# A change to a kernel

A Trainium2 kernel in raw Bass for eight cores. Each change is traced through the code before it is run; then its result is given, and at the end why.

## The inputs

From the reference program:

~~~python
kernel_name = 'mk_macaron_d1_jaxref_1024_bb3f45'
def setup_inputs(seed: int = 0):
    np.random.seed(seed)
    _w = jnp.asarray
    def _L0_attn_setup():
        import jax, jax.numpy as jnp
        import numpy as np
        B, S, E, H = (4, 4096, 1024, 16)
        D = E // H
        def _xavier(key, out_f, in_f):
            lim = float(np.sqrt(6.0 / (in_f + out_f)))
            return jax.random.uniform(key, (out_f, in_f), jnp.float32, -lim, lim)
        def _feature_map(t):
            return jax.nn.elu(t) + 1.0
        key = jax.random.key(seed)
        ks = jax.random.split(key, 9)
        x = jax.random.normal(ks[0], (B, S, E), jnp.float32)
        Wq = _xavier(ks[1], E, E)
        Wk = _xavier(ks[2], E, E)
        Wv = _xavier(ks[3], E, E)
        Wo = _xavier(ks[4], E, E)
        bq = jnp.zeros((E,), jnp.float32)
        bk = jnp.zeros((E,), jnp.float32)
        bv = jnp.zeros((E,), jnp.float32)
        bo = jnp.zeros((E,), jnp.float32)
        return {'x': x, 'Wq': Wq, 'bq': bq, 'Wk': Wk, 'bk': bk, 'Wv': Wv, 'bv': bv, 'Wo': Wo, 'bo': bo}
    _L0_attn_in = _L0_attn_setup()
    def _L0_ffn_setup():
        import jax, jax.numpy as jnp
        import numpy as np
        DIM = 1024
        MOE_HID = 512
        SHARED_HID = 2048
        N_EXPERTS = 16
        TOP_K = 2
        NORM_TOPK_PROB = True
        key = jax.random.key(seed)
        ks = jax.random.split(key, 9)
        s = 0.02
        x = jax.random.normal(ks[0], (2, 1024, DIM), dtype=jnp.float32)
        Wg = jax.random.normal(ks[1], (N_EXPERTS, DIM), dtype=jnp.float32) * s
        We_gate = jax.random.normal(ks[2], (N_EXPERTS, MOE_HID, DIM), dtype=jnp.float32) * s
        We_up = jax.random.normal(ks[3], (N_EXPERTS, MOE_HID, DIM), dtype=jnp.float32) * s
        We_down = jax.random.normal(ks[4], (N_EXPERTS, DIM, MOE_HID), dtype=jnp.float32) * s
        Ws_gate = jax.random.normal(ks[5], (SHARED_HID, DIM), dtype=jnp.float32) * s
        Ws_up = jax.random.normal(ks[6], (SHARED_HID, DIM), dtype=jnp.float32) * s
        Ws_down = jax.random.normal(ks[7], (DIM, SHARED_HID), dtype=jnp.float32) * s
        Wsg = jax.random.normal(ks[8], (1, DIM), dtype=jnp.float32) * s
        return {'x': x, 'Wg': Wg, 'We_gate': We_gate, 'We_up': We_up, 'We_down': We_down, 'Ws_gate': Ws_gate, 'Ws_up': Ws_up, 'Ws_down': Ws_down, 'Wsg': Wsg}
    _L0_ffn_in = _L0_ffn_setup()
    _d = {
        "L0_attn_x": _L0_attn_in["x"],
        "L0_attn_Wq": _L0_attn_in["Wq"],
        "L0_attn_bq": _L0_attn_in["bq"],
        "L0_attn_Wk": _L0_attn_in["Wk"],
        "L0_attn_bk": _L0_attn_in["bk"],
        "L0_attn_Wv": _L0_attn_in["Wv"],
        "L0_attn_bv": _L0_attn_in["bv"],
        "L0_attn_Wo": _L0_attn_in["Wo"],
        "L0_attn_bo": _L0_attn_in["bo"],
        "L0_ffn_Wg": _L0_ffn_in["Wg"],
        "L0_ffn_We_gate": _L0_ffn_in["We_gate"],
        "L0_ffn_We_up": _L0_ffn_in["We_up"],
        "L0_ffn_We_down": _L0_ffn_in["We_down"],
        "L0_ffn_Ws_gate": _L0_ffn_in["Ws_gate"],
        "L0_ffn_Ws_up": _L0_ffn_in["Ws_up"],
        "L0_ffn_Ws_down": _L0_ffn_in["Ws_down"],
        "L0_ffn_Wsg": _L0_ffn_in["Wsg"],
    }
    _x0 = _d["L0_attn_x"]
    _d["L0_attn_x"] = jax.random.normal(jax.random.fold_in(jax.random.key(seed), 1), (8, 2048, 1024), dtype=_x0.dtype)
    del _x0
    return _d
~~~

## The kernel

This version passes the check below. Parts that the changes do not touch are left out, as marked.

~~~python
import numpy as np
from contextlib import ExitStack
import concourse.bass as bass
import concourse.mybir as mybir
from concourse.bass_utils import run_bass_kernel_spmd
F32 = mybir.dt.float32
BF16 = mybir.dt.bfloat16
I32 = mybir.dt.int32
AF = mybir.ActivationFunctionType
ALU = mybir.AluOpType
AX = mybir.AxisListType
D = 1024
T = 2048
KC = D // 128
NCH = T // 128
# ... lines 16 to 34 left out
def build():
# ... lines 36 to 54 left out
    x1_d = nc.dram_tensor("x1_d", [T, D], F32)
    x2_d = nc.dram_tensor("x2_d", [T, D], F32)
    R1 = 16512
    R2 = R1 + 65536
    W3 = R2 + 32768
    SS = W3 + 73728
    WK = SS + 16384
    def at(name, off, shape, dtype=F32):
        return nc.alloc_sbuf_tensor_at(name, shape, dtype, offset=off)
    hsh = at("hsh", R1, [128, 16, T], BF16)
    xnTa = at("xnTa", R1, [128, KC, T], BF16)
    xn_tok = at("xn_tok", R1 + 32768, [128, NCH, D], BF16)
# ... lines 67 to 69 left out
    wgt = [at(f"wgt{l}", W3 + 24576 * l, [128, 4096], BF16) for l in range(LANES)]
    wup = [at(f"wup{l}", W3 + 24576 * l + 8192, [128, 4096], BF16) for l in range(LANES)]
    wdn = [at(f"wdn{l}", W3 + 24576 * l + 16384, [128, 4096], BF16) for l in range(LANES)]
    xin6 = [at(f"xin6_{i}", W3 + 49152 + 4096 * i, [128, D]) for i in range(6)]
    wv = at("wv", W3, [128, KC, D], BF16)
    wq = at("wq", W3 + 16384, [128, KC, D], BF16)
    bkb = at("bkb", W3 + 32768, [128, D])
    bvb = at("bvb", W3 + 36864, [128, D])
    Kacc = at("Kacc", W3 + 40960, [128, D])
    bob = at("bob", W3 + 45056, [128, D])
# ... lines 80 to 86 stand in the diff
    ss = [at(f"ss{i}", SS + 4096 * i, [128, 2048], BF16) for i in range(4)]
    wk = at("wk", SS, [128, KC, D], BF16)
    ysb = [at(f"ysb{i}", WK + 4096 * i, [128, D]) for i in range(2)]
    hT = [at(f"hT{i}", WK + 8192 + 1024 * i, [128, 512], BF16) for i in range(2)]
    ht = at("ht", WK + 10240, [128, 512], BF16)
    sg = at("sg", WK + 11264, [128, 512], BF16)
    xgT = [at(f"xgT{i}", WK + 12288 + 2048 * i, [128, KC, 128], BF16) for i in range(2)]
    xg = [at(f"xg{i}", WK + 16384 + 2048 * i, [128, D], BF16) for i in range(2)]
    ssg = at("ssg", WK + 20480, [128, 512], BF16)
    zt = at("zt", WK + 16384, [128, D], BF16)
    rL = at("rL", WK, [128, 17 * 16])
    rA = at("rA", WK + 1088, [128, 256])
    rB = at("rB", WK + 2112, [128, 256])
    oh1 = at("oh1", WK + 3136, [128, 256])
    oh2 = at("oh2", WK + 4160, [128, 256])
    rM = at("rM", WK + 5184, [128, 272], BF16)
    rk = at("rk", WK + 5728, [128, 272])
    rT = at("rT", WK + 6816, [128, 256])
    cmp = at("cmp", WK + 7840, [128, 768])
    m1 = at("m1", WK + 10912, [128, 16])
    m2 = at("m2", WK + 10976, [128, 16])
    mx = at("mx", WK + 11040, [128, 16])
    nb = at("nb", WK + 11104, [128, 16])
    be = at("be", WK + 11168, [128, 16])
    bs = at("bs", WK + 11232, [128, 16])
    eb = at("eb", WK + 11296, [128, 48])
    same = at("same", WK + 11488, [128, 48])
    posf = at("posf", WK + 11680, [128, 32])
    xn1 = [at(f"xn1_{i}", WK + 2048 * i, [128, D], BF16) for i in range(2)]
    kshi = at("kshi", WK, [128, D], BF16)
    kslo = at("kslo", WK + 2048, [128, D], BF16)
    kt = [at(f"kt{i}", WK + 4096 + 2048 * i, [128, 512]) for i in range(2)]
    kr = [at(f"kr{i}", WK + 8192 + 1024 * i, [128, 512], BF16) for i in range(2)]
    ke = [at(f"ke{i}", WK + 10240 + 1024 * i, [128, 512], BF16) for i in range(2)]
    Ksb = [at(f"Ksb{i}", WK + 12288 + 2048 * i, [128, D], BF16) for i in range(2)]
    Vsb = [at(f"Vsb{i}", WK + 16384 + 2048 * i, [128, D], BF16) for i in range(2)]
    dsb = at("dsb", WK + 16384, [16, 512])
    rbf = at("rbf", WK + 18432, [16, 512], BF16)
    ksmat = at("ksmat", WK + 19456, [128, KC, 16], BF16)
    CO = WK + 21504
# ... lines 127 to 143 left out
    mv = at("mv", CO + 2336, [128, NCH, 2])
    ve = at("ve", CO + 2464, [128, NCH])
    rs = at("rs", CO + 2528, [128, NCH])
    st = [at(f"st{i}", CO + 2592 + 64 * i, [128, 2, 6]) for i in range(2)]
    bq = at("bq", CO + 2720, [128, KC])
    nbq = at("nbq", CO + 2752, [128, KC])
    with ExitStack() as ctx:
        pb = [ctx.enter_context(nc.psum_tensor(f"pb{i}", [128, 512], F32)) for i in range(8)]
        xtb = pb[2][:, :].bitcast(BF16)
        htb = pb[3][:, :].bitcast(BF16)
        def sem(name):
            return ctx.enter_context(nc.semaphore(name))
        def sems(name, n):
            return [sem(f"{name}{i}") for i in range(n)]
        d_wg, d_sc, d_z, d_bq, d_bo = sem("d_wg"), sem("d_sc"), sem("d_z"), sem("d_bq"), sem("d_bo")
        d_ss, d_gt, d_up, d_dn = sems("d_ss", 4), sems("d_gt", 3), sems("d_up", 3), sems("d_dn", 3)
# ... lines 160 to 166 stand in the diff
        s_nx, s_xt, s_xe = sem("s_nx"), sem("s_xt"), sem("s_xe")
        s_lg, s_rt, s_rk = sem("s_lg"), sem("s_rt"), sem("s_rk")
        s_bx, s_bxe, s_g, s_u, s_sl = sem("s_bx"), sem("s_bxe"), sem("s_g"), sem("s_u"), sem("s_sl")
        s_h, s_ht, s_hte, s_d = sem("s_h"), sem("s_ht"), sem("s_hte"), sem("s_d")
        s_y0, s_y1 = sem("s_y0"), sem("s_y1")
        s_sg, s_su, s_ssl, s_hs, s_sd = sem("s_sg"), sem("s_su"), sem("s_ssl"), sem("s_hs"), sem("s_sd")
        s_ex, s_scr, s_xa, s_xb, s_x1 = sem("s_ex"), sem("s_scr"), sem("s_xa"), sem("s_xb"), sem("s_x1")
        s_k, s_kt, s_kr, s_kn, s_ke, s_kf = sem("s_k"), sem("s_kt"), sem("s_kr"), sem("s_kn"), sem("s_ke"), sem("s_kf")
        s_v, s_vv, s_kv, s_ka, s_khl = sem("s_v"), sem("s_vv"), sem("s_kv"), sem("s_ka"), sem("s_khl")
        s_ks, s_ksm, s_kvt, s_m, s_ma, s_md = sem("s_ks"), sem("s_ksm"), sem("s_kvt"), sem("s_m"), sem("s_ma"), sem("s_md")
        s_q, s_qr, s_qn, s_qe, s_qf = sem("s_q"), sem("s_qr"), sem("s_qn"), sem("s_qe"), sem("s_qf")
        s_den, s_da, s_rbf, s_r, s_qz = sem("s_den"), sem("s_da"), sem("s_rbf"), sem("s_r"), sem("s_qz")
        s_o, s_xo, s_x2 = sem("s_o"), sem("s_xo"), sem("s_x2")
        block = ctx.enter_context(nc.Block())
        def wait(e, s, v):
            if v > 0:
                e.wait_ge(s, v)
        def half(ap, n):
            return ap[:, n * 512:(n + 1) * 512]
        def ch(c):
            return slice(c * 128, (c + 1) * 128)
# ... lines 188 to 195 left out
        def _(e):
            def xt(n, c):
                i = n * 16 + c
                src = xn1[c % 2] if n == 1 else xn_tok[:, c, :]
                e.wait_ge(s_nx, i + 1)
                wait(e, s_xe, i)
                if n == 0 and c == 0:
                    e.wait_ge(s_c, 9)
                if n == 1 and c == 0:
                    e.wait_ge(s_bxe, NSLOT)
                for kc in range(KC):
                    m = e.transpose(xtb[:, ch(kc)], src[:, ch(kc)], identb[:, :])
                m.then_inc(s_xt, 1)
            def lg(f, c):
# ... lines 210 to 214 left out
                for kc in range(KC):
                    m = e.matmul(pb[3][:, c * 17:c * 17 + 17], xnT[:, kc, ch(c)], wg[:, kc, :],
                                 start=(kc == 0), stop=(kc == KC - 1))
                m.then_inc(s_lg, 1)
            def rank(f):
                e.wait_ge(s_rt, f * NRT + 16)
                if f == 1:
                    e.wait_ge(s_x2, 32)
                e.matmul(pb[4][:, 0:272], trib[:, :], rM[:, :], start=True, stop=False)
                for c in range(NCH):
                    m = e.matmul(bass.AP(pb[4], (c + 1) * 16, [[512, 128], [16, 16 - c], [1, 16]]), onesb[:, :],
                                 bass.AP(rM, c * 16, [[272, 128], [0, 16 - c], [1, 16]]),
                                 start=False, stop=(c == NCH - 1))
                m.then_inc(s_rk, 1)
            def shared(f, s):
# ... lines 230 to 232 left out
                wait(e, s_ssl, u)
                if u == 64:
                    e.wait_ge(s_da, 4)
                    e.wait_ge(s_qz, 32)
                for kc in range(KC):
                    m = e.matmul(pb[6][:, :], ss[j % 4][:, ch(kc)], xnT[:, kc, t * 512:(t + 1) * 512],
                                 start=(kc == 0), stop=(kc == KC - 1))
                m.then_inc(s_sg, 1)
                wait(e, s_hs, u)
                for kc in range(KC):
                    m = e.matmul(pb[7][:, :], ss[j % 4][:, ch(8 + kc)], xnT[:, kc, t * 512:(t + 1) * 512],
                                 start=(kc == 0), stop=(kc == KC - 1))
                m.then_inc(s_su, 1)
            def bxt(f, p):
                g = f * NSLOT + p
                e.wait_ge(d_xg[p % 2], 16 * (f * 24 + p // 2 + 1))
                wait(e, s_bxe, g)
                if p == 0:
                    e.wait_ge(s_xe, LNF[f] * 16 + 16)
                for kc in range(KC):
                    m = e.transpose(xtb[:, ch(kc)], xg[p % 2][:, ch(kc)], identb[:, :])
                m.then_inc(s_bx, 1)
            def gate_up(f, p):
# ... lines 256 to 259 left out
                wait(e, s_sl, g)
                if f and p == 0:
                    e.wait_ge(s_qn, 32)
                for kc in range(KC):
                    m = e.matmul(pb[0][:, :], xgT[p % 2][:, kc, :], half(wgt[l], kc),
# ... lines 265 to 267 left out
                wait(e, s_h, g)
                for kc in range(KC):
                    m = e.matmul(pb[1][:, :], xgT[p % 2][:, kc, :], half(wup[l], kc),
                                 start=(kc == 0), stop=(kc == KC - 1))
                m.then_inc(s_u, 1)
            def down(f, p):
# ... lines 274 to 279 left out
                wait(e, s_y0, g)
                for n in range(2):
                    if n == 1:
                        wait(e, s_y1, g)
                    for hc in range(4):
                        m = e.matmul(pb[4 + n][:, :], hT[p % 2][:, ch(hc)],
# ... lines 286 to 288 left out
            def hid_t(f, p):
                g = f * NSLOT + p
                e.wait_ge(s_h, g + 1)
                wait(e, s_hte, g)
                if p == 0:
                    e.wait_ge(s_rt, f * NRT + 1)
                for hc in range(4):
                    m = e.transpose(htb[:, ch(hc)], ht[:, ch(hc)], identb[:, :])
                m.then_inc(s_ht, 1)
            def blocks(f):
# ... lines 299 to 301 left out
                for p in range(NSLOT):
# ... lines 303 to 310 left out
                    if p == NSLOT - 1:
                        sh_down(f, 0)
# ... lines 313 to 315 left out
            def sh_down(f, c):
                b = sd_bank(f, c)
                if c == 0:
                    e.wait_ge(d_wsd, 16 * (f + 1))
                    e.wait_ge(s_hs, 64 * (f + 1))
                elif c == 1:
                    e.wait_ge(s_y0, NSLOT * (f + 1))
                    e.wait_ge(s_y1, NSLOT * (f + 1))
                else:
                    e.wait_ge(s_x1, 2 * c if f == 0 else 32 + 2 * (c - 1))
                for n in range(2):
                    for hc in range(16):
                        m = e.matmul(pb[b + n][:, :], hsh[:, hc, ch(c)],
                                     wsd[:, hc * 1024 + n * 512:hc * 1024 + n * 512 + 512],
                                     start=(hc == 0), stop=(hc == 15))
                    m.then_inc(s_sd, 1)
            def keys(c):
# ... lines 333 to 337 left out
                for n in range(2):
                    wait(e, s_kt, 2 * (c - 1) + n + 1)
                    for kc in range(KC):
                        m = e.matmul(pb[n][:, :], xnTa[:, kc, ch(c)], half(wk[:, kc, :], n),
                                     start=(kc == 0), stop=(kc == KC - 1))
                    m.then_inc(s_k, 1)
            def values(c):
# ... lines 345 to 347 left out
                for n in range(2):
                    wait(e, s_vv, 2 * (c - 1) + n + 1)
                    for kc in range(KC):
                        m = e.matmul(pb[6 + n][:, :], xnTa[:, kc, ch(c)], half(wv[:, kc, :], n),
                                     start=(kc == 0), stop=(kc == KC - 1))
                    m.then_inc(s_v, 1)
            def kv(c):
                e.wait_ge(s_kf, 2 * c + 2)
                e.wait_ge(s_vv, 2 * c + 2)
                if c == 0:
                    e.wait_ge(s_hte, NSLOT)
                for h in range(16):
                    p0, col = 64 * (h % 2), 64 * (h // 2)
                    m = e.matmul(pb[3][p0:p0 + 64, col:col + 64], Vsb[c % 2][:, h * 64:(h + 1) * 64],
                                 Ksb[c % 2][:, h * 64:(h + 1) * 64],
# ... lines 363 to 377 stand in the diff
                    e.wait_ge(d_wq, 16)
                if q < 2:
                    e.wait_ge(s_kt, 32)
                wait(e, s_qn, q - 1)
                if qc == 0:
                    e.wait_ge(s_xe, 16 + 4 * t + 4)
                for kc in range(KC):
                    m = e.matmul(pb[q % 2][:, :], wq[:, kc, ch(qc)], xnTa[:, kc, t * 512:(t + 1) * 512],
                                 start=(kc == 0), stop=(kc == KC - 1))
                m.then_inc(s_q, 1)
            def ksum():
                e.wait_ge(s_khl, 2)
                e.wait_ge(s_vv, 32)
                for kc in range(KC):
                    e.matmul(pb[6][:, kc:kc + 1], kshi[:, ch(kc)], onesb[:, 0:1], start=True, stop=False)
                    m = e.matmul(pb[6][:, kc:kc + 1], kslo[:, ch(kc)], onesb[:, 0:1], start=False, stop=True)
                m.then_inc(s_ks, 1)
            def kv_out():
                e.wait_ge(s_kvt, 2)
                e.wait_ge(d_wo, 16)
                e.wait_ge(s_x1, 32)
                for kc in range(KC):
                    for n in range(2):
                        wait(e, s_ma if n == 0 else s_md, kc)
                        e.matmul(pb[4 + n][:, :], KVTbd[:, kc, :], half(wo[:, kc, :], n),
                                 start=True, stop=True).then_inc(s_m, 1)
# ... lines 404 to 410 stand in the diff
                m.then_inc(s_den, 1)
# ... lines 412 to 422 stand in the diff
                    e.wait_ge(s_qz, 8 * t + 8)
                if c == 0:
                    e.wait_ge(s_ma, 8)
                    e.wait_ge(s_md, 8)
                else:
                    e.wait_ge(s_x2, 2 * (c - 1) + n + 1)
                for kc in range(KC):
# ... lines 430 to 436 stand in the diff
                        if (cc, n) == (2, 0):
                            xt(2, 4 * t)
                        if (cc, n) == (3, 0):
                            lg(1, 4 * t)
                            xt(2, 4 * t + 1)
# ... lines 442 to 448 stand in the diff
                    if qc >= 2:
                        recip_rows(t - 1, qc - 2)
                    if t >= 2:
                        if qc == 0:
                            xt(2, 4 * t - 6)
                        if qc == 2:
                            lg(1, 4 * t - 6)
                            xt(2, 4 * t - 5)
# ... lines 457 to 469 stand in the diff
                    if i:
                        lg(0, 4 * t + i - 1)
                lg(0, 4 * t + 3)
                for i in range(4 if t < 3 else 2):
                    shared(0, 4 * t + i)
            rank(0)
            blocks(0)
            keys_values()
            for qc in range(KC):
                query(0, qc)
            ksum()
# ... lines 481 to 491 stand in the diff
                    if (cc, n) == (0, 0):
                        xt(2, 10)
                    if (cc, n) == (0, 1):
                        lg(1, 10)
                    if (cc, n) == (1, 0):
                        xt(2, 11)
                    if (cc, n) == (1, 1):
                        lg(1, 11)
                    if (cc, n) == (2, 0):
                        xt(2, 12)
                    if (cc, n) == (3, 0):
                        lg(1, 12)
                        xt(2, 13)
            shared(1, 0)
            lg(1, 13)
            xt(2, 14)
            shared(1, 1)
            lg(1, 14)
            xt(2, 15)
# ... lines 511 to 516 left out
            for c in range(1, NCH):
                sh_down(1, c)
        @block.scalar
        def _(e):
            def evac(n, c):
# ... lines 522 to 528 left out
                e.activation(dst[:, :, ch(c)], xtb.rearrange("p (k q) -> p k q", q=128), AF.Copy).then_inc(s_xe, 1)
            def s_silu(f, s):
                u = f * 64 + s
                e.wait_ge(s_sg, u + 1)
                wait(e, s_hs, u)
                e.activation(ssg[:, :], pb[6][:, :], AF.Silu).then_inc(s_ssl, 1)
            def blocks(f):
# ... lines 536 to 538 left out
                for p in range(-1, NSLOT + 1):
                    g = f * NSLOT + p
                    if 0 <= p < NSLOT:
                        e.wait_ge(s_g, g + 1)
                        wait(e, s_h, g)
                        e.activation(sg[:, :], pb[0][:, :], AF.Silu).then_inc(s_sl, 1)
                    if p + 1 < NSLOT:
                        e.wait_ge(s_bx, g + 2)
                        wait(e, s_u, g)
                        e.activation(xgT[(p + 1) % 2][:, :, :], xtb.rearrange("p (k q) -> p k q", q=128),
                                     AF.Copy).then_inc(s_bxe, 1)
                    if p >= 1:
                        e.wait_ge(s_d, 2 * (g - 1) + 1)
                        wait(e, d_ys[(p - 1) % 2], 16 * (f * 24 + (p - 1) // 2))
                        e.activation(half(ysb[(p - 1) % 2], 0), pb[4][:, :], AF.Copy).then_inc(s_y0, 1)
# ... lines 554 to 556 left out
                wait(e, s_scr, 8 * f)
                e.activation(ex[:, 0:16], dl[:, :], AF.Exp).then_inc(s_ex, 1)
                e.activation(ex[:, 16:32], l16[:, :], AF.Exp, scale=-1.0).then_inc(s_ex, 1)
            def key_map(c):
                for n in range(2):
                    i = 2 * c + n
                    e.wait_ge(s_kt, i + 1)
                    wait(e, s_kf, i - 1)
# ... lines 565 to 569 left out
            def query_map(t, qc):
# ... lines 571 to 576 left out
                wait(e, s_qf, q - 1)
                e.activation(kr[q % 2][:, :], pb[q % 2][:, :], AF.Relu, bias=bq[:, qc:qc + 1]).then_inc(s_qr, 1)
                wait(e, s_qe, q - 1)
# ... lines 580 to 594 left out
            for c in range(NCH):
# ... lines 596 to 617 left out
            evac(2, 14)
            s_silu(1, 1)
            evac(2, 15)
            s_silu(1, 2)
            s_silu(1, 3)
            s_silu(1, 4)
            blocks(1)
        @block.vector
# ... lines 626 to 636 stand in the diff
            def norm(n, c, src):
                i = n * 16 + c
                e.wait_ge(s_rs, i + 1)
                if n == 1:
                    if c == 0:
                        e.wait_ge(d_ys[0], 16 * 24)
                        e.wait_ge(d_ys[1], 16 * 24)
                    if c >= 2:
                        e.wait_ge(s_xt, 16 + c - 1)
                    dst = xn1[c % 2][:, :]
                else:
                    dst = xn_tok[:, c, :]
                    if n == 2 and c == 0:
                        e.wait_ge(s_sd, 32)
                e.tensor_scalar(dst, src[:, :], mv[:, c, 0:1], rs[:, c:c + 1],
                                op0=ALU.subtract, op1=ALU.mult).then_inc(s_nx, 1)
# ... lines 653 to 662 left out
            def route(f):
                b = f * NRT
                e.wait_ge(s_lg, f * 16 + 16)
                if f == 1:
                    e.wait_ge(s_qe, 32)
                    e.wait_ge(s_qf, 32)
                    e.wait_ge(s_r, 32)
                    e.wait_ge(s_den, 4)
                    e.wait_ge(s_ks, 1)
# ... lines 672 to 677 stand in the diff
                    for l in range(LANES):
                        e.wait_ge(d_gt[l], 16 * STEPS)
                        e.wait_ge(d_up[l], 16 * STEPS)
                        e.wait_ge(d_dn[l], 16 * STEPS)
                else:
                    e.wait_ge(s_c, 9)
                L3 = bass.AP(rL, 0, [[272, 128], [17, 16], [1, 16]])
                e.tensor_copy(rL[:, :], pb[3][:, 0:272]).then_inc(s_rt, 1)
# ... lines 686 to 691 left out
                e.tensor_tensor(v3(rB, 16, 16), v3(rA, 16, 16), over_c(iotaD, 16, 16),
                                op=ALU.mult).then_inc(s_rt, 1)
# ... lines 694 to 699 left out
                e.scalar_tensor_tensor(v3(rA, 16, 16), v3(oh1, 16, 16), -BIG, L3,
                                       op0=ALU.mult, op1=ALU.add).then_inc(s_rt, 1)
# ... lines 702 to 708 left out
                e.tensor_tensor(v3(rT, 16, 16), v3(rB, 16, 16), over_c(iotaD, 16, 16),
                                op=ALU.mult).then_inc(s_rt, 1)
# ... lines 711 to 717 left out
                e.tensor_tensor(rM[:, 0:256], oh1[:, :], oh2[:, :], op=ALU.add).then_inc(s_rt, 1)
# ... lines 719 to 726 left out
                e.tensor_reduce(nb[:, :], v3(cmp, 16, 16), axis=AX.X, op=ALU.add).then_inc(s_rt, 1)
                e.wait_ge(s_rt, b + 19)
                e.tensor_tensor_scan(be[:, :], nb[:, :], nb[:, :], 0.0, op0=ALU.add,
# ... lines 730 to 733 left out
                e.scalar_tensor_tensor(v3(rT, 16, 16), over_c(bs, 16, 16), 128.0,
                                       bass.AP(rk, 0, [[272, 128], [16, 16], [1, 16]]),
                                       op0=ALU.mult, op1=ALU.add).then_inc(s_rt, 1)
                e.wait_ge(s_rt, b + 22)
                e.tensor_tensor(rA[:, :], oh1[:, :], rT[:, :], op=ALU.mult).then_inc(s_rt, 1)
                e.tensor_tensor(rB[:, :], oh2[:, :], rT[:, :], op=ALU.mult).then_inc(s_rt, 1)
                e.wait_ge(s_rt, b + 23)
                e.tensor_reduce(posf[:, 0:16], v3(rA, 16, 16), axis=AX.X, op=ALU.add).then_inc(s_rt, 1)
                e.wait_ge(s_rt, b + 24)
                e.tensor_reduce(posf[:, 16:32], v3(rB, 16, 16), axis=AX.X, op=ALU.add).then_inc(s_rt, 1)
# ... lines 744 to 748 left out
                e.tensor_reduce(eb[:, :], v3(cmp, 48, 16), axis=AX.X, op=ALU.add).then_inc(s_rt, 1)
# ... lines 750 to 755 left out
                e.tensor_scalar(eb[:, :], eb[:, :], 128.0, iotaP[:, 0:1], op0=ALU.mult,
                                op1=ALU.add).then_inc(s_rt, 1)
                e.wait_ge(s_rt, b + 33)
                e.scalar_tensor_tensor(eb[:, :], same[:, :], SKIP, eb[:, :], op0=ALU.mult,
                                       op1=ALU.add).then_inc(s_rt, 1)
                e.wait_ge(s_rt, b + 34)
                e.tensor_copy(idx[:, :], eb[:, :]).then_inc(s_rt, 1)
            def blocks(f):
# ... lines 764 to 766 left out
                for p in range(NSLOT + 1):
                    g = f * NSLOT + p
                    if p < NSLOT:
                        e.wait_ge(s_sl, g + 1)
                        e.wait_ge(s_u, g + 1)
                        wait(e, s_ht, g)
                        e.tensor_mul(ht[:, :], sg[:, :], pb[1][:, :]).then_inc(s_h, 1)
                    if p >= 1:
                        e.wait_ge(s_d, 2 * (g - 1) + 2)
                        wait(e, d_ys[(p - 1) % 2], 16 * (f * 24 + (p - 1) // 2))
                        e.tensor_copy(half(ysb[(p - 1) % 2], 1), pb[5][:, :]).then_inc(s_y1, 1)
                    if p < NSLOT:
                        e.wait_ge(s_ht, g + 1)
                        wait(e, s_d, 2 * (g - 1))
# ... lines 781 to 783 left out
            def scores(f):
# ... lines 785 to 788 left out
                e.tensor_scalar(ex1[:, :], ex[:, :], 1.0, None, op0=ALU.add).then_inc(s_scr, 1)
# ... lines 790 to 792 left out
                e.tensor_scalar(sc[:, :], ex1[:, :], 0.5, None, op0=ALU.mult).then_inc(s_scr, 1)
                e.wait_ge(s_scr, b + 3)
                e.tensor_tensor(s2c[:, :], sc[:, 0:16], ex[:, 0:16], op=ALU.mult).then_inc(s_scr, 5)
                e.wait_ge(s_scr, b + 8)
            def combine_routed(f, c):
# ... lines 798 to 800 left out
                e.scalar_tensor_tensor(xin[c % 3][:, :], yg[y % 3][:, :], sc[:, c:c + 1], xin[c % 3][:, :],
                                       op0=ALU.mult, op1=ALU.add).then_inc(s_xa, 1)
                e.wait_ge(s_xa, f * 16 + c + 1)
                e.wait_ge(d_yg[(y + 1) % 3], 16 * ((y + 1) // 3 + 1))
                e.scalar_tensor_tensor(xin[c % 3][:, :], yg[(y + 1) % 3][:, :], s2c[:, c:c + 1], xin[c % 3][:, :],
                                       op0=ALU.mult, op1=ALU.add).then_inc(s_xb, 1)
            def combine_shared(f, c):
                bank = 6 if (c == 0 or (f == 1 and c % 2 == 0)) else 4
                e.wait_ge(s_xb, f * 16 + c + 1)
                for n in range(2):
                    e.wait_ge(s_sd, f * 32 + 2 * c + n + 1)
                    e.scalar_tensor_tensor(half(xin[c % 3], n), pb[bank + n][:, :], sc[:, 16 + c:17 + c],
                                           half(xin[c % 3], n), op0=ALU.mult, op1=ALU.add).then_inc(s_x1, 1)
                if f == 0:
                    e.wait_ge(s_x1, 2 * c + 2)
                    stats(1, c, xin[c % 3])
            def key_bias(c, n):
                i = 2 * c + n
                e.wait_ge(s_k, i + 1)
                wait(e, s_ke, i - 1)
                if i == 0:
                    e.wait_ge(d_bo, 48)
                e.tensor_tensor(kt[n][:, :], pb[n][:, :], half(bkb, n), op=ALU.add).then_inc(s_kt, 1)
            def value_bias(c, n):
                i = 2 * c + n
                e.wait_ge(s_v, i + 1)
                wait(e, s_kv, c - 1)
                e.tensor_tensor(half(Vsb[c % 2], n), pb[6 + n][:, :], half(bvb, n), op=ALU.add).then_inc(s_vv, 1)
            def key_sum(c, n):
                i = 2 * c + n
                e.wait_ge(s_ke, i + 1)
                wait(e, s_kv, c - 1)
                wait(e, s_ka, c - 1)
                e.tensor_tensor(half(Ksb[c % 2], n), kr[n][:, :], ke[n][:, :], op=ALU.add).then_inc(s_kf, 1)
            def keys_values():
                combine_routed(0, 0)
                combine_shared(0, 0)
                norm(1, 0, xin[0])
                combine_routed(0, 1)
                for c in range(NCH):
                    if c + 1 < NCH:
                        combine_shared(0, c + 1)
                    key_bias(c, 0)
# ... lines 844 to 853 stand in the diff
                q = t * 8 + qc
                e.wait_ge(s_qe, q + 1)
                if t >= 2 and qc == 0:
                    e.wait_ge(s_o, 8 * (t - 1))
                if q == 0:
                    e.wait_ge(s_v, 32)
                e.tensor_tensor(Qf[t % 2][:, qc, :], kr[q % 2][:, :], ke[q % 2][:, :],
                                op=ALU.add).then_inc(s_qf, 1)
            def recip(t):
                e.wait_ge(s_den, t + 1)
                wait(e, s_rbf, t)
                if t == 0:
                    e.wait_ge(s_kv, 16)
                e.tensor_scalar(dsb[:, :], pb[6][0:16, :], Z_EPS, None, op0=ALU.add).then_inc(s_da, 1)
                e.wait_ge(s_da, t + 1)
                wait(e, s_r, 8 * t)
                with nc.allow_low_precision(reason="a cast of the float32 reciprocal, which the broadcast takes as bf16"):
                    e.reciprocal(rbf[:, :], dsb[:, :]).then_inc(s_rbf, 1)
            def q_scale(t, k):
                e.wait_ge(s_r, 8 * t + k + 1)
# ... lines 874 to 900 stand in the diff
                    if qc >= 2:
# ... lines 902 to 908 stand in the diff
                for i in range(4):
                    c = 4 * t + i
                    e.wait_ge(d_xin[c % 6], 16 * (c // 6 + 1))
                    stats(0, c, xin6[c % 6])
                    if c:
                        norm(0, c - 1, xin6[(c - 1) % 6])
                    if t:
                        s_mul(0, c - 4)
            norm(0, 15, xin6[15 % 6])
# ... lines 918 to 922 left out
            e.wait_ge(s_kv, 16)
# ... lines 924 to 928 left out
            e.wait_ge(s_ks, 1)
            e.wait_ge(s_z0, 3)
            for i in range(2):
                e.tensor_copy(bass.AP(ksmat, 64 * i * 128 + i, [[128, 64], [18, KC]]),
                              pb[6][64 * i:64 * i + 64, 0:KC]).then_inc(s_ksm, 1)
            for kc in range(KC):
                e.wait_ge(s_m, 2 * kc + 2)
                e.tensor_copy(Mw[:, kc, 512:1024], pb[5][:, :]).then_inc(s_md, 1)
            recip(0)
# ... lines 938 to 953 stand in the diff
            blocks(1)
            scores(1)
            for c in range(NCH):
                combine_routed(1, c)
                combine_shared(1, c)
        @block.gpsimd
        def _(e):
            last_row = e.to_reg(NEXP * 128 - 1)
            def rstd(n, c):
                i = n * 16 + c
                e.wait_ge(s_mv, i + 1)
                if n and c == 0:
                    e.wait_ge(s_nx, n * 16)
                e.tensor_scalar(ve[:, c:c + 1], mv[:, c, 1:2], LN_EPS, None, op0=ALU.add).then_inc(s_ve, 1)
                e.wait_ge(s_ve, i + 1)
# ... lines 969 to 1009 left out
            def dispatch(f):
                e.wait_ge(s_nx, LNF[f] * 16 + 16)
# ... lines 1012 to 1022 left out
                load_gate(f, 0)
                for c in range(8, 16):
                    scatter(0, c)
                load_up(f, 0)
                for c in range(8):
                    scatter(1, c)
                load_down(f, 0)
                for c in range(8, 16):
# ... lines 1031 to 1038 stand in the diff
                if f == 1:
                    e.wait_ge(s_m, 16)
                    e.wait_ge(s_r, 32)
                load_gate(f, 2)
                load_up(f, 2)
                ss_after(f, -1)
                load_down(f, 2)
            def blocks(f):
# ... lines 1047 to 1062 left out
            def gather(f, q):
# ... lines 1064 to 1071 left out
                elif f == 1:
                    e.wait_ge(s_r, 32)
# ... lines 1074 to 1098 left out
            for c in range(NCH):
# ... lines 1100 to 1106 left out
            def kacc(c):
# ... lines 1108 to 1110 left out
                else:
                    e.wait_ge(s_ka, c)
                    e.tensor_tensor(Kacc[:, :], Kacc[:, :], Ksb[c % 2][:, :], op=ALU.add).then_inc(s_ka, 1)
            rstd(1, 0)
            for c in range(NCH):
# ... lines 1116 to 1118 left out
                if c + 1 < NCH:
# ... lines 1120 to 1125 left out
            for i in range(3):
                e.wait_ge(d_xst[i], 16 * ((18 - i) // 3))
            e.memset(KVTbd[:, :, :], 0.0).then_inc(s_z0, 1)
            e.memset(esel[:, :], 0.0).then_inc(s_z0, 1)
            e.wait_ge(s_z0, 2)
            e.affine_select(out=bass.AP(esel, 0, [[KC * 128, 16], [128, KC], [64, 2], [1, 64]]),
                            in_=bass.AP(esel, 0, [[KC * 128, 16], [128, KC], [64, 2], [1, 64]]),
                            compare_op=ALU.not_equal, fill=1.0, base=0,
                            pattern=[[-2, KC], [-1, 2], [0, 64]], channel_multiplier=1).then_inc(s_es, 1)
            kacc(NCH - 1)
            e.wait_ge(s_ka, 16)
            e.wait_ge(s_xt, 32)
            e.tensor_copy(kshi[:, :], Kacc[:, :]).then_inc(s_khl, 1)
            e.wait_ge(s_khl, 1)
            e.tensor_tensor(kslo[:, :], Kacc[:, :], kshi[:, :], op=ALU.subtract).then_inc(s_khl, 1)
            e.wait_ge(s_kv, 16)
            e.memset(ksmat[:, :, :], 0.0).then_inc(s_z0, 1)
# ... lines 1143 to 1156 stand in the diff
        @block.sync
        def _(e):
            def blocks(f):
                e.wait_ge(d_sc, 512 * (f + 1))
                e.wait_ge(s_rt, NRT * (f + 1))
                for p in range(2):
                    e.dma_start(xg[p][:, :], xs_d[blk(p) * 128:(blk(p) + 1) * 128, :]).then_inc(d_xg[p], 16)
                for p in range(NSLOT + 2):
# ... lines 1165 to 1179 left out
            for c in range(1, NCH):
                if c >= 6:
                    e.wait_ge(s_nx, c - 5)
# ... lines 1183 to 1189 left out
            e.dma_start(bob[:, :], bass.AP(bo_d, 0, [[0, 128], [1, D]])).then_inc(d_bo, 16)
            for c in range(NCH):
                e.wait_ge(s_x1, 2 * c + 2)
                e.dma_start(x1_d[c * 128:(c + 1) * 128, :], xin[c % 3][:, :]).then_inc(d_xst[c % 3], 16)
                if c + 3 < NCH:
                    e.wait_ge(d_xst[c % 3], 16 * (c // 3 + 1))
                    e.wait_ge(s_nx, 16 + c + 1)
                    e.dma_start(xin[c % 3][:, :], x_in[(c + 3) * 128:(c + 4) * 128, :]).then_inc(d_xr[0][c % 3], 16)
            for i in range(3):
                e.wait_ge(d_xst[i], 16 * ((18 - i) // 3))
# ... lines 1200 to 1218 stand in the diff
                e.wait_ge(s_x1, 32 + 2 * c + 2)
                e.dma_start(out[c * 128:(c + 1) * 128, :], xin[c % 3][:, :]).then_inc(d_out[c % 3], 16)
                if c + 3 < NCH:
                    e.wait_ge(d_out[c % 3], 16 * (c // 3 + 1))
                    e.dma_start(xin[c % 3][:, :], x2_d[(c + 3) * 128:(c + 4) * 128, :]).then_inc(d_xr[1][c % 3], 16)
            for i in range(3):
                e.wait_ge(d_out[i], 16 * ((18 - i) // 3))
    return nc
# ... lines 1227 to 1270 left out
~~~

## The check

Each version is built for the chip and then run in the instruction-level simulator with its race detector on. The run must end, and the outputs must be finite and agree with the reference within bounds. A version can fail by a data race, a semaphore race, a deadlock, NaN or inf, wrong values, a read of memory that it has not written, or a refusal by the build. The simulator fills memory that was never written with NaN and refuses most reads of bytes that still belong to an earlier tile.

## Change 1, to the kernel above

~~~diff
--- before.py
+++ after.py
@@ -80,7 +80,8 @@
     xin = [at(f"xin{i}", W3 + 49152 + 4096 * i, [128, D]) for i in range(3)]
     yg = [at(f"yg{i}", W3 + 61440 + 4096 * i, [128, D]) for i in range(3)]
     Qf = [at(f"Qf{i}", W3 + 8192 * i, [128, KC, 512], BF16) for i in range(2)]
-    x1r = [at(f"x1r{i}", W3 + 32768 + 4096 * i, [128, D]) for i in range(3)]
+    x1r = [at(f"x1r{i}", off, [128, D]) for i, off in
+           enumerate((W3 + 32768, W3 + 36864, W3 + 40960, W3 + 69632, WK + 12288, WK))]
     Mw = at("Mw", W3 + 49152, [128, KC, D], BF16)
     KVTbd = at("KVTbd", W3 + 65536, [128, KC, 128], BF16)
     esel = at("esel", W3 + 67584, [16, KC * 128], BF16)
@@ -160,7 +161,7 @@
         d_wsd, d_wk, d_wv, d_wq, d_wo = sem("d_wsd"), sem("d_wk"), sem("d_wv"), sem("d_wq"), sem("d_wo")
         d_yg, d_xin = sems("d_yg", 3), sems("d_xin", 6)
         d_xr = [sems("d_xra", 3), sems("d_xrb", 3)]
-        d_xst, d_x1r, d_x2s, d_out = sems("d_xst", 3), sems("d_x1r", 3), sems("d_x2s", 3), sems("d_out", 3)
+        d_xst, d_x1r, d_x2s, d_out = sems("d_xst", 3), sems("d_x1r", 6), sems("d_x2s", 6), sems("d_out", 3)
         d_xg, d_ys = sems("d_xg", 2), sems("d_ys", 2)
         s_c, s_nbq, s_zt, s_es, s_z0 = sem("s_c"), sem("s_nbq"), sem("s_zt"), sem("s_es"), sem("s_z0")
         s_bn, s_mv, s_ve, s_rs = sem("s_bn"), sem("s_mv"), sem("s_ve"), sem("s_rs")
@@ -363,15 +364,16 @@
                                  start=(c == 0 and h < 2), stop=(c == NCH - 1 and h >= 14))
                 m.then_inc(s_kv, 1)
             def keys_values():
+                sh_down(0, 1)
+                xt(1, 0)
                 for c in range(NCH):
-                    xt(1, c)
-                    if c + 1 < NCH:
-                        sh_down(0, c + 1)
                     keys(c)
                     values(c)
-                    if c:
-                        kv(c - 1)
-                kv(NCH - 1)
+                    if c + 1 < NCH:
+                        xt(1, c + 1)
+                    if c + 2 < NCH:
+                        sh_down(0, c + 2)
+                    kv(c)
             def query(t, qc):
                 q = t * 8 + qc
                 if q == 0:
@@ -404,7 +406,7 @@
             def denom(t):
                 e.wait_ge(s_qf, 8 * t + 8)
                 e.wait_ge(s_ksm, 2)
-                wait(e, s_da, t)
+                wait(e, s_qz, 8 * t)
                 for kc in range(KC):
                     m = e.matmul(pb[6][0:16, :], ksmat[:, kc, :], Qf[t % 2][:, kc, :],
                                  start=(kc == 0), stop=(kc == KC - 1))
@@ -412,11 +414,13 @@
             def recip_rows(t, k):
                 r = 8 * t + k
                 e.wait_ge(s_rbf, t + 1)
-                wait(e, s_qz, r)
+                wait(e, s_qz, r - 1)
                 if r == 0:
                     e.wait_ge(s_es, 1)
                     e.wait_ge(s_vv, 32)
-                e.matmul(pb[7][:, :], esel[:, ch(k)], rbf[:, :], start=True, stop=True).then_inc(s_r, 1)
+                if k == 1:
+                    e.wait_ge(s_da, t + 1)
+                e.matmul(pb[7 - k % 2][:, :], esel[:, ch(k)], rbf[:, :], start=True, stop=True).then_inc(s_r, 1)
             def out_proj(t, cc, n):
                 c = 4 * t + cc
                 if cc == 0 and n == 0:
@@ -430,7 +434,7 @@
                     m = e.matmul(pb[4 + n][:, :], Qf[t % 2][:, kc, ch(cc)], half(Mw[:, kc, :], n),
                                  start=(kc == 0), stop=(kc == KC - 1))
                 m.then_inc(s_o, 1)
-            def out_quarter(t, after):
+            def out_quarter(t):
                 for cc in range(4):
                     for n in range(2):
                         out_proj(t, cc, n)
@@ -442,7 +446,11 @@
                         if t == 2 and 2 * cc + n >= 2:
                             recip_rows(3, 2 * cc + n - 2)
                 lg(1, 4 * t + 1)
-                after()
+                if t < 2:
+                    denom(t + 1)
+                else:
+                    recip_rows(3, 6)
+                    recip_rows(3, 7)
             def query_quarter(t):
                 for qc in range(KC):
                     query(t, qc)
@@ -457,13 +465,9 @@
                         if qc == 4:
                             lg(1, 4 * t - 5)
                 recip_rows(t - 1, 6)
-                denom(t)
                 recip_rows(t - 1, 7)
-            def nothing():
-                pass
-            def last_rows():
-                recip_rows(3, 6)
-                recip_rows(3, 7)
+                if t == 3:
+                    denom(3)
             for t in range(4):
                 for i in range(4):
                     xt(0, 4 * t + i)
@@ -481,11 +485,11 @@
             kv_out()
             denom(0)
             query_quarter(1)
-            out_quarter(0, nothing)
+            out_quarter(0)
             query_quarter(2)
-            out_quarter(1, nothing)
+            out_quarter(1)
             query_quarter(3)
-            out_quarter(2, last_rows)
+            out_quarter(2)
             for cc in range(4):
                 for n in range(2):
                     out_proj(3, cc, n)
@@ -626,11 +630,12 @@
         def _(e):
             def stats(n, c, src):
                 i = n * 16 + c
-                if c == 0 and n:
-                    e.wait_ge(s_nx, n * 16)
-                    e.wait_ge(s_ve, n * 16)
+                if c == 0 and n == 1:
+                    e.wait_ge(s_nx, 16)
+                    e.wait_ge(s_ve, 16)
                 wait(e, s_mv, i - 1)
-                e.bn_stats(st[c % 2][:, 0, :], half(src, 0)).then_inc(s_bn, 1)
+                if n < 2:
+                    e.bn_stats(st[c % 2][:, 0, :], half(src, 0)).then_inc(s_bn, 1)
                 e.bn_stats(st[c % 2][:, 1, :], half(src, 1)).then_inc(s_bn, 1)
                 e.wait_ge(s_bn, 2 * i + 2)
                 e.bn_aggr(mv[:, c, :], st[c % 2][:, :, :]).then_inc(s_mv, 1)
@@ -672,6 +677,8 @@
                     e.wait_ge(s_kv, 16)
                     e.wait_ge(s_ex, 2)
                     e.wait_ge(s_scr, 8)
+                    e.wait_ge(d_x2s[4], 32)
+                    e.wait_ge(d_x2s[5], 32)
                     e.wait_ge(d_yg[0], 16 * 11)
                     e.wait_ge(d_yg[1], 16 * 11)
                     e.wait_ge(d_yg[2], 16 * 10)
@@ -844,10 +851,10 @@
                     if c + 1 < NCH:
                         norm(1, c + 1, xin[(c + 1) % 3])
                     key_bias(c, 1)
+                    value_bias(c, 0)
+                    value_bias(c, 1)
                     if c + 2 < NCH:
                         combine_routed(0, c + 2)
-                    value_bias(c, 0)
-                    value_bias(c, 1)
                     key_sum(c, 0)
                     key_sum(c, 1)
             def query_sum(t, qc):
@@ -874,27 +881,34 @@
                 e.wait_ge(s_qf, 8 * t + k + 1)
                 if k == 0:
                     e.wait_ge(s_den, t + 1)
-                e.tensor_tensor(Qf[t % 2][:, k, :], Qf[t % 2][:, k, :], pb[7][:, :], op=ALU.mult).then_inc(s_qz, 1)
+                e.tensor_tensor(Qf[t % 2][:, k, :], Qf[t % 2][:, k, :], pb[7 - k % 2][:, :],
+                                op=ALU.mult).then_inc(s_qz, 1)
             def resid(c, n):
                 e.wait_ge(s_o, 2 * c + n + 1)
                 e.wait_ge(s_xo, c + 1)
-                e.tensor_tensor(half(x1r[c % 3], n), pb[4 + n][:, :], half(x1r[c % 3], n),
+                e.tensor_tensor(half(x1r[c % 6], n), pb[4 + n][:, :], half(x1r[c % 6], n),
                                 op=ALU.add).then_inc(s_x2, 1)
-                if n == 1:
-                    e.wait_ge(s_x2, 2 * c + 2)
-                    stats(2, c, x1r[c % 3])
+                e.wait_ge(s_x2, 2 * c + n + 1)
+                if n == 0:
+                    if c == 0:
+                        e.wait_ge(s_nx, 32)
+                        e.wait_ge(s_ve, 32)
+                    e.wait_ge(s_mv, 32 + c - 1)
+                    e.bn_stats(st[c % 2][:, 0, :], half(x1r[c % 6], 0)).then_inc(s_bn, 1)
+                else:
+                    stats(2, c, x1r[c % 6])
             def out_quarter(t):
                 for cc in range(4):
                     c = 4 * t + cc
                     resid(c, 0)
                     if cc:
-                        norm(2, c - 1, x1r[(c - 1) % 3])
+                        norm(2, c - 1, x1r[(c - 1) % 6])
                     if t == 2 and cc >= 1:
                         q_scale(3, 2 * cc - 2)
                     resid(c, 1)
                     if t == 2 and cc >= 1:
                         q_scale(3, 2 * cc - 1)
-                norm(2, 4 * t + 3, x1r[(4 * t + 3) % 3])
+                norm(2, 4 * t + 3, x1r[(4 * t + 3) % 6])
             def query_quarter(t):
                 for qc in range(KC):
                     query_sum(t, qc)
@@ -902,7 +916,8 @@
                         q_scale(t - 1, qc - 2)
                 q_scale(t - 1, 6)
                 q_scale(t - 1, 7)
-                recip(t)
+                if t == 3:
+                    recip(3)
             e.wait_ge(d_bq, 16)
             e.tensor_scalar(nbq[:, :], bq[:, :], -1.0, None, op0=ALU.mult).then_inc(s_nbq, 1)
             for t in range(4):
@@ -938,16 +953,18 @@
             for t in range(1, 4):
                 query_quarter(t)
                 out_quarter(t - 1)
+                if t < 3:
+                    recip(t)
                 if t == 3:
                     q_scale(3, 6)
                     q_scale(3, 7)
             for cc in range(4):
                 resid(12 + cc, 0)
                 if cc:
-                    norm(2, 11 + cc, x1r[(11 + cc) % 3])
+                    norm(2, 11 + cc, x1r[(11 + cc) % 6])
                 resid(12 + cc, 1)
             s_mul(1, 0)
-            norm(2, 15, x1r[15 % 3])
+            norm(2, 15, x1r[15 % 6])
             s_mul(1, 1)
             s_mul(1, 2)
             route(1)
@@ -1031,8 +1048,8 @@
                     scatter(1, c)
                 load_gate(f, 1)
                 if f == 1:
-                    for i in range(3):
-                        e.wait_ge(d_x2s[i], 16 * ((18 - i) // 3))
+                    for i in range(6):
+                        e.wait_ge(d_x2s[i], 16 * ((21 - i) // 6))
                     e.wait_ge(s_nx, 48)
                 load_up(f, 1)
                 load_down(f, 1)
@@ -1143,14 +1160,14 @@
             for j in range(4):
                 load_ss(1, j)
             def resid_bias(c):
-                e.wait_ge(d_x1r[c % 3], 16 * (c // 3 + 1))
-                e.tensor_tensor(x1r[c % 3][:, :], x1r[c % 3][:, :], bob[:, :], op=ALU.add).then_inc(s_xo, 1)
-            for c in range(3):
+                e.wait_ge(d_x1r[c % 6], 16 * (c // 6 + 1))
+                e.tensor_tensor(x1r[c % 6][:, :], x1r[c % 6][:, :], bob[:, :], op=ALU.add).then_inc(s_xo, 1)
+            for c in range(4):
                 resid_bias(c)
             for c in range(NCH):
                 rstd(2, c)
-                if c + 3 < NCH:
-                    resid_bias(c + 3)
+                if c + 4 < NCH:
+                    resid_bias(c + 4)
             blocks(1)
             for q in range(32):
                 gather(1, q)
@@ -1200,19 +1217,24 @@
             e.wait_ge(s_kt, 32)
             e.wait_ge(s_vv, 32)
             e.wait_ge(s_khl, 2)
-            for c in range(3):
+            for c in range(6):
+                if c == 4:
+                    e.wait_ge(s_kv, 16)
+                if c == 5:
+                    e.wait_ge(s_ks, 1)
                 e.dma_start(x1r[c][:, :], x1_d[c * 128:(c + 1) * 128, :]).then_inc(d_x1r[c], 16)
             for c in range(NCH):
                 e.wait_ge(s_x2, 2 * c + 2)
-                e.dma_start(x2_d[c * 128:(c + 1) * 128, :], x1r[c % 3][:, :]).then_inc(d_x2s[c % 3], 16)
-                if c + 3 < NCH:
-                    e.wait_ge(d_x2s[c % 3], 16 * (c // 3 + 1))
-                    e.wait_ge(s_nx, 32 + c + 1)
-                    e.dma_start(x1r[c % 3][:, :], x1_d[(c + 3) * 128:(c + 4) * 128, :]).then_inc(d_x1r[c % 3], 16)
+                e.dma_start(x2_d[c * 128:(c + 1) * 128, :], x1r[c % 6][:, :]).then_inc(d_x2s[c % 6], 16)
+                if c >= 1 and c + 5 < NCH:
+                    b = c - 1
+                    e.wait_ge(d_x2s[b % 6], 16 * (b // 6 + 1))
+                    e.wait_ge(s_nx, 32 + b + 1)
+                    e.dma_start(x1r[b % 6][:, :], x1_d[(b + 6) * 128:(b + 7) * 128, :]).then_inc(d_x1r[b % 6], 16)
             blocks(1)
             e.wait_ge(s_d, 4 * NSLOT)
-            for i in range(3):
-                e.wait_ge(d_x2s[i], 16 * ((18 - i) // 3))
+            for i in range(6):
+                e.wait_ge(d_x2s[i], 16 * ((21 - i) // 6))
             for c in range(3):
                 e.dma_start(xin[c][:, :], x2_d[c * 128:(c + 1) * 128, :]).then_inc(d_xr[1][c], 16)
             for c in range(NCH):
~~~

### Trace

1. The diff in order.
   - `x1r`: 3 slots become 6: W3+32768, W3+36864, W3+40960, W3+69632, WK+12288, WK.
   - `d_x1r`, `d_x2s`: 6 semaphores each.
   - PE `keys_values`: `sh_down(0,1)` first; per chunk keys, values, `xt(1,c+1)`, `sh_down(0,c+2)`, `kv(c)`.
   - `denom` waits `s_qz` 8t. `recip_rows` alternates pb[7] and pb[6], waits `s_qz` r-1, and at k==1 `s_da`.
   - PE `out_quarter` ends with `denom(t+1)` or rows 6 and 7; `query_quarter(3)` ends with `denom(3)`.
   - Vector: `stats` skips its first `bn_stats` for LN 2, `resid` does it; `route(1)` waits `d_x2s[4]`, `[5]`; value biases move before `combine_routed`; `q_scale` alternates banks; `recip` moves.
   - GpSimd: bias lead 4, `d_x2s` totals over six. Sync: six initial loads, with the refill lagging one chunk.

2. Slot 3 bytes. `esel` starts at W3+67584 and takes 1024 bf16 = 2048 bytes, so it ends at 69632, where slot 3 begins; slot 3 ends at 73728 = SS. The old owner is `yg[2]`. Could a phase-0 gather or read still be live? The first load waits `s_vv` 32. `combine_routed(0,15)` runs in vector iteration 13, and iteration 14's `combine_shared(0,15)` waits `s_xb` 16 before the last value bias. Both the gather and its readers are finished.

3. Slot 4 bytes: WK+12288 to 16384, exactly `Ksb[0..1]`. Readers are `kv` on PE and `kacc` on GpSimd. Sync waits `s_kv` 16 at c==4, and `s_khl` 2 follows `e.wait_ge(s_ka, 16)`. `dsb` starts at WK+16384, just past it. The later owner is `xgT`, written in `blocks(1)` after the `xg` load, for which sync waits `s_rt` NRT*2; `route(1)` waits `d_x2s[4]` 32.

4. Slot 5 bytes: WK to 4096, exactly `kshi` and `kslo`. PE reads them in `ksum`, covered by `s_ks` 1; the GpSimd read of `kshi` is covered by `s_khl` 2. `kt` starts at 4096. The later owners in `route(1)` are `rL`, `rA`, `rB` and part of `oh1`: its first write follows `d_x2s[5]` 32. `norm(2,11)` reads the slot on Vector earlier, and its `s_nx` reaches PE and returns through `s_lg` 32.

5. Totals: chunks 0,6,12 / 1,7,13 / 2,8,14 / 3,9,15 give three stores on slots 0 to 3; slots 4 and 5 get two (4,10 and 5,11). `(21 - i) // 6` gives 3,3,3,3,2,2. All three printed consumers agree: 32 in route, and 48 or 32 on GpSimd and sync. `load_up(1,1)`, `load_down(1,1)` and lane 2 follow these waits, so slots 0 to 3 are free of readers; `s_nx` 48 covers norms.

6. Refill: at c=1, b=0 loads chunk 6 into slot 0 after `d_x2s[0]` 16 and `s_nx` 33. At c=6, b=5 loads chunk 11. At c=10, b=9 loads chunk 15 into slot 3 after `d_x2s[3]` 32 (stores 3 and 9) and `s_nx` 42. Chunks 6 to 15 all arrive. Is any semaphore shared by two stores in flight? The store of c=6 on slot 0 follows the wait at c=1; c=10 on slot 4 follows the wait at c=5; c=15 on slot 3 follows c=10. None is.

7. Does the bias lead hang? After `rstd(2,c)`, `resid_bias(c+4)` waits for chunk c+4. For c=2 that is chunk 6, issued at sync c=1, needing `s_x2` 4 and `norm(2,0)`, both earlier on Vector. For c=11, chunk 15 needs sync c=10 and `norm(2,9)`. `resid(4,0)` needs `s_xo` 5, which needs only `rstd(2,0)`. No cycle.

8. PE against Vector in keys/values. Start: `sh_down(0,1)` needs `s_y0`, `s_y1`; `xt(1,0)` needs `norm(1,0)`, which needs only `sh_down(0,0)`. Iteration c: Vector `combine_shared(0,c+1)` needs `sh_down(0,c+1)`, issued one iteration earlier. `key_bias(c,0)` then frees `norm(1,c+1)`, so `xt(1,c+1)` follows. `sh_down(0,c+2)` needs `s_x1` 2c+4, already given by that `combine_shared`. `kv(c)` needs `key_sum(c)`, after `combine_routed(0,c+2)`, which does not need `kv(c)`. The last trip skips both guards. Scalar's loop is left out, but Vector formerly also had `norm(1,c+1)` before `key_sum(c)` and `norm(1,c+2)` after it, so either fitting evacuation order still progresses.

9. Overlap: `xnTa` shares bytes with `hsh` rows 0 to 7. `evac(1,c)` may overwrite only after `sh_down(0,c)`; `norm(1,c)` depends through stats on `combine_shared(0,c)`, which waits that `s_sd`. Banks: values(0) in pb[6], pb[7] follow `xt(1,0)`, hence the shared combine of chunk 0. `sh_down(0,1)` in pb[4], pb[5] has its own `s_y0`/`s_y1` waits.

10. Alternating banks. Row r reuses the bank of row r-2; `s_qz` r-1 means scale r-2 is finished. At r=0 pb[7] is covered by `s_vv` 32. At k==1, pb[6] holds the denominators; `s_da` t+1 marks Vector's read of them done. Next `denom(t)` waits `s_qz` 8t, so scale k=7 of t-1 has left pb[6]. The Trainium skill's PSUM page makes two engines on one bank and quadrant a collision; here `q_scale` reads the bank that PE is not writing. `shared(1,0)` waits `s_qz` 32 and `s_da` 4.

11. Order of the denominators. PE: denom 0, query 1, out 0 ending with denom 1, query 2, out 1 ending with denom 2, query 3 ending with denom 3, out 2. Vector: recip 0, query 1, out 0, recip 1, query 2, out 1, recip 2, query 3 with recip 3, out 2. They match. `denom(1)` reads `Qf[1]` before `q_scale(1,0)`, which waits `s_den` 2. `recip(1)` waits `s_r` 8 before overwriting `rbf`; row 7 came in query 1. In out 2, row 5 needs `s_qz` 28, supplied at Vector cc=2, so no wait circles.

12. Statistics. For c=0, `resid` waits `s_nx` 32, `s_ve` 32 and `s_mv` 31, so `st[0]` of i=30 is free. Each half follows its own `s_x2` wait: 2c+1, then 2c+2. Two `s_bn` per chunk keep `2 * i + 2` exact: 66 at c=0, 96 at c=15. The Trainium skill's VectorE page warns that same-engine reads need a semaphore, and these waits supply it.

13. The printed names total about 126 semaphores, under the 256 on the core, of which some are reserved. Operands stay legal: Vector takes one PSUM input in `q_scale` and `resid`.

14. Weighing: no fault was followed to a failure. The riskiest new access is the odd reciprocal row written to pb[6] over the denominators, closed by `e.wait_ge(s_da, t + 1)` at k==1 and `s_qz` 8t in `denom`. Next is slot 5 over `kshi`, closed by `s_ks` 1. Left-out Scalar lines hold the remaining doubt. The version is expected to pass.

Verdict before the run: it passes the check (chance of passing: 85 in 100).

### Result

The version passed the check. It also gave the right result on a Trainium2 chip.

## Why change 1 passed

A near version failed with a data race:

~~~text
RaceCondition: Single-core race (core 0)
WRITE(rL_104) without proper synchronization with prior op READ(x1r5_83) that updates d_x2s5 to 32, but this WRITE only waited on d_x2s5 >= 16. The prior op is SDMA packets on HWDGE queue of SP (qSPDynamicHW) engines 0,1,2,3,4,5,6,7,8,9,10,11,12,13,14,15 (#175 on engine 0).
Prior Instruction I-17277 :  SP DMACopy out=[dt.float32@x2_d_set+1441792:[[1024, 128], [1, 1024]]] in=[dt.float32@x1r5_83_set:[[1024, 128], [1, 1024]]] queue=qSPDynamicHW mode=Copy oob_is_err=True cce_op=AluOpType.bypass single_packet=False ant_dge_precooked=True  update:S[d_x2s5]+=16
[cut]
~~~

From that version to this one:

~~~diff
--- before.py
+++ after.py
@@ -678,4 +678,6 @@
                     e.wait_ge(s_ex, 2)
                     e.wait_ge(s_scr, 8)
+                    e.wait_ge(d_x2s[4], 32)
+                    e.wait_ge(d_x2s[5], 32)
                     e.wait_ge(d_yg[0], 16 * 11)
                     e.wait_ge(d_yg[1], 16 * 11)
~~~

The place where the near version failed is slot 5 of `x1r`, which hunk 1 puts at `WK`, 4096 bytes long. `rL`, `rA`, `rB` and the first part of `oh1` lie there, and `route(1)` writes them. Chunks 5 and 11 use the slot. The store of chunk 11 may still be reading it by DMA after Vector has finished with the chunk, so Vector's own order does not protect those bytes.

The line that does is `e.wait_ge(d_x2s[5], 32)`, ahead of `e.tensor_copy(rL[:, :], pb[3][:, 0:272])`. Two stores of 16 make 32.

The near version lacks this line and the one for slot 4. Its message names the pair: a write of `rL` against a read of `x1r5` by the DMA to offset 1441792, which is 11 × 131072, chunk 11. The count of 16 it had reached likely comes through Sync's wait before refilling slot 5. Slot 4 overlaps no printed routing buffer; no run shown here lacks only its wait.

Before the change no `x1r` slot lay in `WK`. The deciding rule comes from the code and message, and the DMA skill page agrees: only the full completion count shows that a transfer is done.

The trace in hindsight. Step 4 decided it: it named `rL` as a later owner of slot 5 and closed it with `d_x2s[5]` 32, the line the near version lacks.

Two side claims are false. Step 7: `s_xo` 5 "needs only `rstd(2,0)`"; `resid_bias(4)` also waits `d_x1r[4]` 16, and that load waits `s_kv` 16. Step 8: `norm(1,0)` "needs only `sh_down(0,0)`"; it also waits `s_rs` 17 and both `d_ys` at 384. Neither closes a cycle.

Step 8 leaned on left-out Scalar lines and step 9 on the left-out `sd_bank`; the simulator pass settles those doubts for the simulator, and the chip run gave the right result.

To carry over. When a buffer that a DMA stores from is moved onto bytes with another later owner, find that owner's first write and check that it waits for the full count of the last store from that slot; the compute engine having finished with the data is not enough.
